# A change to a kernel

A Trainium2 kernel in raw Bass for eight cores. Each change is traced through the code before it is run; then its result is given, and at the end why.

## The inputs

The reference program's inputs, by name, type and shape, before any split over the cores:

~~~text
L0_attn_hidden_states: float32 [16, 2048, 1024]
L0_attn_Wq: float32 [1024, 1024]
L0_attn_bq: float32 [1024]
L0_attn_Wk: float32 [1024, 1024]
L0_attn_bk: float32 [1024]
L0_attn_Wv: float32 [1024, 1024]
L0_attn_bv: float32 [1024]
L0_attn_Wo: float32 [1024, 1024]
L0_attn_bo: float32 [1024]
L0_attn_rel_k: float32 [41, 64]
L0_attn_rel_v: float32 [41, 64]
L0_ffn_rhs: float32 [1024, 1024]
L1_attn_Wq: float32 [256, 1024]
L1_attn_Wk: float32 [256, 1024]
L1_attn_Wv: float32 [1024, 1024]
L1_attn_Wo: float32 [1024, 1024]
L1_attn_gamma: float32 [16]
L1_attn_beta: float32 [16]
L1_ffn_w_gate: float32 [4096, 1024]
L1_ffn_w_up: float32 [4096, 1024]
L1_ffn_w_down: float32 [1024, 4096]
~~~

## The kernel

This version passes the check below. Parts that the changes do not touch are left out, as marked.

~~~python
import numpy as np
import ml_dtypes
from contextlib import ExitStack
import concourse.bass as bass
import concourse.mybir as mybir
from concourse.bass_utils import run_bass_kernel_spmd
F32 = mybir.dt.float32
BF16 = mybir.dt.bfloat16
F8 = mybir.dt.float8e4
ALU = mybir.AluOpType
AT = mybir.ActivationFunctionType
AX = mybir.AxisListType
AP = bass.AP
T, D = 2048, 1024
NCORES = 8
NSEQ = 2
NT = T // 128
NTILE = NSEQ * NT
# ... lines 19 to 35 left out
    def sem(self, name):
        if name not in self.named:
            self.named[name] = self.nc.alloc_semaphore(name=name)
        return self.named[name]
# ... lines 40 to 45 left out
    def sbuf(self, stack, name, shape, dt):
        return stack.enter_context(self.nc.sbuf_tensor(name, shape, dt))
# ... lines 48 to 124 left out
def phase_qkv(pr, t):
    nc, d = pr.nc, pr.d
    with ExitStack() as ps:
# ... lines 128 to 179 left out
        NG = NTILE // 4
        with nc.Block() as blk:
# ... lines 182 to 199 left out
            def sp_prog(s):
# ... lines 201 to 248 left out
                for G in range(NG):
# ... lines 250 to 255 left out
                    for r in range(4):
# ... lines 257 to 265 left out
                        for p in (2 * r, 2 * r + 1):
                            n = G * 8 + p
                            cols = slice(qt * 512, (qt + 1) * 512)
# ... lines 269 to 280 left out
                n = NG * 8
                s.wait_ge(c_bg, 96)
                for i in range(2):
# ... lines 284 to 289 left out
                    s.wait_ge(xq_st[i], 16 * NG // 2)
            blk.sync(sp_prog)
            def pe_prog(pe):
# ... lines 293 to 309 left out
                for G in range(NG):
# ... lines 311 to 336 left out
            def act_prog(a):
                def norm(g):
# ... lines 339 to 344 left out
                    a.activation(xnb[g % 2][:], xt[g % 3][:], AT.Identity, bias=nmr[:, g:g + 1],
                                 scale=rstd[:, g:g + 1]).then_inc(xnb_ok, 1)
# ... lines 347 to 362 left out
                for G in range(NG):
# ... lines 364 to 385 left out
            def dve_prog(v):
# ... lines 387 to 392 left out
                def norm(g):
                    c = slice(g, g + 1)
# ... lines 395 to 397 left out
                    v.tensor_scalar(nmr[:, c], mv[:, 2 * g:2 * g + 1], -1.0, rstd[:, c],
                                    ALU.mult, ALU.mult).then_inc(rstd_ok, 1)
                    v.tensor_scalar(xn[:], xt[g % 3][:], mv[:, 2 * g:2 * g + 1], rstd[:, c], ALU.subtract, ALU.mult)
# ... lines 401 to 403 left out
                    v.tensor_scalar(t["ls0"][:, c], amax[:, c], 1e-12, 1.0 / 127.0, ALU.max, ALU.mult)
# ... lines 405 to 407 left out
                    v.tensor_scalar(xs[:], xn[:], rq[:, c], MAGIC, ALU.mult, ALU.add)
# ... lines 409 to 416 left out
                def rhs_scale():
                    v.drain()
                    v.tensor_scalar(rcol[:, 0:NK], rcol[:, 0:NK], 1e-12, 1.0 / 127.0, ALU.max, ALU.mult)
                    v.drain()
                    v.reciprocal(rcol[:, NK:2 * NK], rcol[:, 0:NK]).then_inc(r_max, 1)
                def rhs_round(k):
# ... lines 423 to 429 left out
                    v.tensor_tensor(rsq[:], rst[q % 2][:], rinv[:], ALU.mult).then_inc(r_use, 1)
# ... lines 431 to 451 left out
                for G in range(NG):
# ... lines 453 to 488 left out
def phase_attn(pr, t):
# ... lines 490 to 502 left out
    FILL0_AT = [-1] * 10 + [k for k in range(5, 16) for _ in range(2)]
    FILL_AT = [k for k in range(31, 39) for _ in range(2)] + [k for k in range(45, 53) for _ in range(2)]
    with ExitStack() as ps:
# ... lines 506 to 525 left out
        sc = [pr.psum(ps, f"b_sc{i}", [128, 1024]) for i in range(2)]
# ... lines 527 to 549 left out
        bd_ok, fin_ok, o_st = pr.sem("b_bd_ok"), pr.sem("b_fin_ok"), pr.sem("b_o_st")
        with nc.Block() as blk:
# ... lines 552 to 595 left out
            def sp_prog(s):
# ... lines 597 to 647 left out
                def inverse(P):
# ... lines 649 to 652 left out
                    if P >= 1:
                        s.wait_ge(fin_ok, 4 * P)
# ... lines 655 to 668 left out
                def store(P):
                    s.wait_ge(fin_ok, 4 * (P + 1))
# ... lines 671 to 711 left out
            def pe_prog(pe):
                def scores(u):
# ... lines 714 to 716 left out
                    q0 = qt * 512
# ... lines 718 to 724 left out
                    kc = slice(ci * 128, ci * 128 + 128)
                    split = min(max(ci * 128 - q0, 0), 512)
                    first = True
                    for tab, a, b in ((k40[i], 0, split), (k0[i], split, 512)):
                        if a < b:
                            for h in range(2):
                                hr = slice(64 * h, 64 * h + 64)
                                ins = pe.matmul(sc[u % 2][:, h * 512 + a:h * 512 + b], tab[hr, kc],
                                                qq[i][hr, q0 + a:q0 + b], start=first, stop=False,
                                                skip_group_check=True, tile_position=(64 * h, 0))
                            first = False
                    for h in range(2):
                        s_ = sc[u % 2][:, h * 512:(h + 1) * 512]
                        tb = tt[i][h]
                        for b in (ci, ci + 1, ci - 1):
# ... lines 740 to 742 left out
                            c = b * 128 - q0
# ... lines 744 to 746 left out
                            elif b == ci + 1:
                                ins = pe.matmul(s_[96:128, c:c + 32], tb[:, base:base + 32], t["ident"][:, 0:32],
                                                start=False, stop=False, skip_group_check=True, tile_position=(0, 96))
                            else:
                                ins = pe.matmul(s_[0:32, c + 96:c + 128], tb[:, base + 160:base + 192],
                                                t["ident"][:, 96:128], start=False, stop=False, skip_group_check=True,
                                                tile_position=(0, 0))
                    ins.then_inc(qk_ok, 1)
                def values(u):
# ... lines 756 to 764 left out
                    for h, dv in ((0, t["dva"]), (1, t["dvb"])):
                        tile = u // 16
                        o_ = oo[2 * (tile % 2) + h]
                        if ci == 0 and h == 0:
# ... lines 769 to 774 left out
                            if qt == 0 and P >= 2:
                                pe.wait_ge(fin_ok, 4 * (P - 1))
# ... lines 777 to 787 left out
                def rel(P, n):
                    i, h, half = P % 2, n // 2, n % 2
                    hr = slice(64 * h, 64 * h + 64)
# ... lines 791 to 798 left out
                    for j in range(8):
                        b = half * 8 + j
                        ins = pe.matmul(relb[n % 2][:, j * NREL:(j + 1) * NREL], qq[i][hr, b * 128:(b + 1) * 128],
                                        t["rkd"][hr, :], start=True, stop=True, tile_position=(64 * h, 0))
# ... lines 803 to 812 left out
                def band(P, qt):
# ... lines 814 to 817 left out
                    if qt >= 2:
                        pe.wait_ge(fin_ok, 4 * P + qt - 1)
# ... lines 820 to 842 left out
            def act_prog(a):
                for u in range(N):
# ... lines 845 to 849 left out
                    a.activation(ex[u % NA][:], sc[u % 2][:], AT.Exp, scale=0.125).then_inc(ex_ok, 1)
            blk.scalar(act_prog)
            def dve_prog(v):
# ... lines 853 to 858 left out
                def fill(P, n):
# ... lines 860 to 864 left out
                    v.scalar_tensor_tensor(tb[:, o:o + 160], t["tmask"][:], rsc[P % 2][:, h * NT + b:h * NT + b + 1], tb[:, o:o + 160],
                                           ALU.mult, ALU.add).then_inc(tf_ok, 1)
# ... lines 867 to 880 left out
                def finish(P, qt):
                    i = P % 2
                    cols = slice(qt * 512, (qt + 1) * 512)
# ... lines 884 to 891 left out
                    v.tensor_tensor(ob[:, cols], of[qt % 2][:], rz[:, cols], ALU.mult).then_inc(fin_ok, 1)
                def evac(tile):
                    P, qt = tile // 4, tile % 4
                    cols = slice(qt * 512, (qt + 1) * 512)
# ... lines 896 to 901 left out
                def scales():
# ... lines 903 to 905 left out
                    v.tensor_scalar(t["swm"][:, 0:3], t["swm"][:, 0:3], 1.0 / (D * INNER), 1e-5, ALU.mult, ALU.max)
# ... lines 907 to 909 left out
                def ternary(m, step):
                    n, j = NW + m, m // (NW // 3)
                    if step == 0:
                        v.wait_ge(wf_ld[n % 2], 16 * (n // 2 + 1))
                        v.tensor_scalar(wf[n % 2][:], wf[n % 2][:], t["sws"][:, j:j + 1], MAGIC, ALU.mult, ALU.add)
# ... lines 915 to 923 left out
                def mask(u):
# ... lines 925 to 931 left out
                    v.tensor_tensor(AP(am[(m - 1) % 3], 0, [[320, 128], [160, 2], [1, hi - lo]]),
                                    AP(ex[u % NA], lo - qt * 512, [[1024, 128], [512, 2], [1, hi - lo]]),
                                    AP(t["amask"], o, [[160, 128], [0, 2], [1, hi - lo]]), ALU.mult).then_inc(mk_ok, 1)
# ... lines 935 to 976 left out
def phase_gate(pr, t):
    nc, d = pr.nc, pr.d
    with ExitStack() as ps:
# ... lines 980 to 995 left out
        NG = NTILE // 4
        with nc.Block() as blk:
            def sp_prog(s):
# ... lines 999 to 1020 left out
                for g in range(NTILE):
# ... lines 1022 to 1026 left out
                    if g % 4 == 3 and g // 4 + 2 < NG:
# ... lines 1028 to 1058 left out
            def act_prog(a):
                for g in range(NTILE):
                    a.wait_ge(g_ev, g + 1)
                    a.activation(gm[g % 2][:], gm[g % 2][:], AT.Silu, scale=t["ls0"][:, g:g + 1]).then_inc(a_ok, 1)
            blk.scalar(act_prog)
            def dve_prog(v):
                v.wait_ge(b_ld, 32)
                def update(g):
# ... lines 1067 to 1070 left out
                    v.tensor_tensor(x1[g % 2][:], sb[g % 2][:], gm[g % 2][:], ALU.mult)
                    v.drain()
                    v.tensor_tensor(x1[g % 2][:], x1[g % 2][:], xt[g % 3][:], ALU.add).then_inc(x_ok, 1)
                for g in range(NTILE):
# ... lines 1075 to 1077 left out
                    v.tensor_tensor(gm[g % 2][:], pG[g % 2][:], rmul[:], ALU.mult).then_inc(g_ev, 1)
# ... lines 1079 to 1082 left out
def phase_lin(pr, t):
    nc, d = pr.nc, pr.d
    with ExitStack() as ps:
        uT = pr.sbuf(ps, "e_uT", [128, 8 * T], BF16)
        v1 = pr.sbuf(ps, "e_v1", [128, NT * NPAIR * 192], BF16)
        one_ok = pr.sem("e_one")
        for sq in range(NSEQ):
            lin_project(pr, t, sq, uT, v1, one_ok)
            lin_attend(pr, t, sq, uT, v1)
def lin_project(pr, t, sq, uT, v1, one_ok):
# ... lines 1093 to 1095 left out
    with ExitStack() as ps:
        wqk = pr.sbuf(ps, f"e_wqk_{sq}", [128, NK * 512], BF16)
        wv = pr.sbuf(ps, f"e_wv_{sq}", [128, NK * D], BF16)
        xt = [pr.sbuf(ps, f"e_x{i}_{sq}", [128, D], F32) for i in range(4)]
        xn = pr.sbuf(ps, f"e_xn_{sq}", [128, D], F32)
        xs = pr.sbuf(ps, f"e_xs_{sq}", [128, D], F32)
        xnb = [pr.sbuf(ps, f"e_xnb{i}_{sq}", [128, D], BF16) for i in range(2)]
        xqb = [pr.sbuf(ps, f"e_xqb{i}_{sq}", [128, D], BF16) for i in range(2)]
        xnT = [pr.sbuf(ps, f"e_xnT{i}_{sq}", [128, D], BF16) for i in range(2)]
        xqT = [pr.sbuf(ps, f"e_xqT{i}_{sq}", [128, NK * 512], BF16) for i in range(2)]
        uc = [pr.sbuf(ps, f"e_uc{i}_{sq}", [128, 512], F32) for i in range(2)]
        us = pr.sbuf(ps, f"e_us_{sq}", [128, 512], F32)
        un = [pr.sbuf(ps, f"e_un{i}_{sq}", [128, 512], F32) for i in range(2)]
        ug = pr.sbuf(ps, f"e_ug_{sq}", [128, 512], F32)
        ub = [pr.sbuf(ps, f"e_ub{i}_{sq}", [128, D], BF16) for i in range(2)]
        st6 = [pr.sbuf(ps, f"e_st{i}_{sq}", [128, 12], F32) for i in range(2)]
        small = pr.sbuf(ps, f"e_small_{sq}", [128, 8 * NT], F32)
        m32 = [pr.sbuf(ps, f"e_m32{i}_{sq}", [128, 32], F32) for i in range(2)]
        v32 = [pr.sbuf(ps, f"e_v32{i}_{sq}", [128, 32], F32) for i in range(2)]
        r32 = [pr.sbuf(ps, f"e_r32{i}_{sq}", [128, 32], F32) for i in range(2)]
# ... lines 1116 to 1118 left out
        pqk = [pr.psum(ps, f"e_pqk{i}_{sq}", [128, 512]) for i in range(2)]
# ... lines 1120 to 1124 left out
        STD, RSTD, NMR, AMAX, RQ = range(5)
# ... lines 1126 to 1136 left out
        with nc.Block() as blk:
            def pool_prog(g_):
# ... lines 1139 to 1142 left out
                for g in range(g0, gend):
                    k = k_of(g)
                    g_.wait_ge(un_ok, k + 1)
                    g_.tensor_tensor(ug[:].rearrange("p (a b) -> p a b", b=16),
                                     un[g % 2][:].rearrange("p (a b) -> p a b", b=16), gam, ALU.mult)
# ... lines 1148 to 1156 left out
            def sp_prog(s):
# ... lines 1158 to 1167 left out
                def queries(qt):
                    s.wait_ge(tu_ev, sq * NT + 4 * qt + 4)
                    s.dma_start(out=d["h_uq"].ap()[:, :, qt * 512:(qt + 1) * 512].rearrange("g p c -> p g c"),
                                in_=uT[:, 0:4 * T].rearrange("p (g c) -> p g c", c=T)[:, :, qt * 512:(qt + 1) * 512]
# ... lines 1172 to 1245 left out
            def act_prog(a):
# ... lines 1247 to 1249 left out
                def norm(g):
# ... lines 1251 to 1253 left out
                    a.activation(xnb[g % 2][:], xt[g % 4][:], AT.Identity, bias=col(NMR, g),
                                 scale=col(RSTD, g)).then_inc(xnb_ok, 1)
# ... lines 1256 to 1266 left out
                def features(g):
                    tl = g - g0
                    a.wait_ge(tu_ok, k_of(g) + 1)
                    a.copy(uT[:].rearrange("p (j c) -> p j c", c=T)[:, :, tl * 128:(tl + 1) * 128],
# ... lines 1271 to 1278 left out
                for g in range(g0, gend):
# ... lines 1280 to 1294 left out
                    a.activation(r32[g % 2][:], v32[g % 2][:], AT.Sqrt, bias=t["cst"][:, 0:1],
                                 scale=1.0 / 16.0).then_inc(sd_ok, 1)
                    if g + 3 < gend:
                        norm(g + 3)
                    if g >= g0 + 2:
                        features(g - 2)
                features(gend - 2)
                features(gend - 1)
            blk.scalar(act_prog)
            def dve_prog(v):
                def stats(g):
                    v.wait_ge(x_ld[g % 4], 16 * ((g - NTILE) // 4 + 1))
                    v.bn_stats(st6[g % 2][:, 0:6], xt[g % 4][:, 0:512])
                    v.bn_stats(st6[g % 2][:, 6:12], xt[g % 4][:, 512:1024])
                    v.drain()
                    v.bn_aggr(mvt[:, 2 * (g - g0):2 * (g - g0) + 2], st6[g % 2][:]).then_inc(mv_ok, 1)
                def norm(g):
                    v.wait_ge(std_ok, g + 1)
                    v.reciprocal(col(RSTD, g), col(STD, g))
                    v.drain()
                    v.tensor_scalar(col(NMR, g), mean(g), -1.0, col(RSTD, g), ALU.mult, ALU.mult).then_inc(rstd_ok, 1)
                    v.tensor_scalar(xn[:], xt[g % 4][:], mean(g), col(RSTD, g), ALU.subtract, ALU.mult)
                    v.drain()
                    v.tensor_reduce(col(AMAX, g), xn[:], AX.X, ALU.max, apply_absolute_value=True)
                    v.drain()
                    ls = t["ls1"][:, g - NTILE:g - NTILE + 1]
                    v.tensor_scalar(ls, col(AMAX, g), 1e-5, 1.0 / 127.0, ALU.max, ALU.mult)
                    v.drain()
                    v.reciprocal(col(RQ, g), ls)
                    v.drain()
                    v.tensor_scalar(xs[:], xn[:], col(RQ, g), MAGIC, ALU.mult, ALU.add)
                    v.drain()
                    if g >= g0 + 2:
                        v.wait_ge(tb_ok, g - 1)
                    v.tensor_scalar(xqb[g % 2][:], xs[:], MAGIC, None, ALU.subtract).then_inc(xqb_ok, 1)
                    v.drain()
                for g in range(g0, g0 + 3):
                    stats(g)
                for g in range(g0, g0 + 3):
                    norm(g)
                for g in range(g0, gend):
                    k = k_of(g)
                    v.wait_ge(pj_ok, k + 1)
                    v.tensor_reduce(m32[g % 2][:], pqk[g % 2][:].rearrange("p (a b) -> p a b", b=16), AX.X, ALU.add)
                    v.drain()
                    v.tensor_scalar(m32[g % 2][:], m32[g % 2][:], 1.0 / 16.0, None, ALU.mult)
                    v.drain()
                    v.tensor_tensor(uc[g % 2][:].rearrange("p (a b) -> p a b", b=16),
                                    pqk[g % 2][:].rearrange("p (a b) -> p a b", b=16),
                                    AP(m32[g % 2], 0, [[32, 128], [1, 32], [0, 16]]), ALU.subtract).then_inc(uc_ok, 1)
                    if g + 3 < gend:
                        stats(g + 3)
                    v.wait_ge(us_ok, k + 1)
                    if k >= 2:
                        v.wait_ge(sd_ok, k - 1)
                    v.tensor_reduce(v32[g % 2][:], us[:].rearrange("p (a b) -> p a b", b=16), AX.X, ALU.add).then_inc(v_ok, 1)
                    if g + 3 < gend:
                        norm(g + 3)
                    v.wait_ge(sd_ok, k + 1)
                    v.reciprocal(r32[g % 2][:], r32[g % 2][:])
                    v.drain()
                    if k >= 2:
                        v.wait_ge(ub_ok, k - 1)
                    v.tensor_tensor(un[g % 2][:].rearrange("p (a b) -> p a b", b=16),
                                    uc[g % 2][:].rearrange("p (a b) -> p a b", b=16),
                                    AP(r32[g % 2], 0, [[32, 128], [1, 32], [0, 16]]), ALU.mult).then_inc(un_ok, 1)
                    v.drain()
            blk.vector(dve_prog)
def lin_attend(pr, t, sq, uT, v1):
    nc, d = pr.nc, pr.d
    GRP = [(qt, g) for qt in range(4) for g in range(4)]
    NG = len(GRP)
    NS = 4 * NG
    NST = NG - 4
    b0, s0, q0 = sq * NG, sq * NS, sq * NST
    KF = 2048 + 256
    with ExitStack() as ps:
        A = [pr.sbuf(ps, f"f_a{i}_{sq}", [128, 2048], BF16) for i in range(3)]
        e4 = [pr.sbuf(ps, f"f_e{i}_{sq}", [128, 2048], F32) for i in range(3)]
        w2 = pr.sbuf(ps, f"f_w2_{sq}", [128, NK * D], BF16)
        kf = [w2[:, i * KF:(i + 1) * KF] for i in range(2)]
# ... lines 1376 to 1385 stand in the diff
        o1 = pr.sbuf(ps, f"f_o1_{sq}", [128, NK * T], BF16)
        s1 = [A[i][:, 0:D] for i in range(2)]
        sc = pr.psum(ps, f"f_sc_{sq}", [128, 2048])
        oo = pr.psum(ps, f"f_oo_{sq}", [128, 2048])
        w_ld = pr.sem("f_wld")
        uk_ld, kf_v, kf_p, kd_ok = pr.sems("f_ukld", 4), pr.sem("f_kfv"), pr.sem("f_kfp"), pr.sem("f_kd_ok")
        Sa_ok, Sd_ok = pr.sem("f_Sa_ok"), pr.sem("f_Sd_ok")
        q_ld, qf_ok, qd_ok = pr.sems("f_qld", 2), pr.sem("f_qf_ok"), pr.sem("f_qd_ok")
        qa_ok, qb_ok, sa_ok, sb_ok = pr.sem("f_qa_ok"), pr.sem("f_qb_ok"), pr.sem("f_sa_ok"), pr.sem("f_sb_ok")
        ma_ok, mb_ok, ava_ok, avb_ok = pr.sem("f_ma_ok"), pr.sem("f_mb_ok"), pr.sem("f_ava_ok"), pr.sem("f_avb_ok")
# ... lines 1396 to 1401 stand in the diff
            if tl >= 2:
                e.wait_ge(kd_ok, 12 * sq + tl - 1)
            W, ko, uo = NK * D, (tl % 2) * KF, 2 * KF + (tl % 4) * 512
            e.tensor_tensor(AP(w2, ko, [[W, 128], [128, 16], [16, 8], [1, 16]]),
                            AP(w2, uo, [[W, 128], [32, 16], [0, 8], [1, 16]]),
                            AP(w2, uo, [[W, 128], [32, 16], [1, 8], [1, 16]]), ALU.mult)
            e.tensor_tensor(AP(w2, ko + 2048, [[W, 128], [16, 16], [1, 16]]),
                            AP(w2, uo, [[W, 128], [32, 16], [1, 16]]),
                            AP(w2, uo + 8, [[W, 128], [32, 16], [1, 16]]), ALU.mult).then_inc(sem, 1)
        with nc.Block() as blk:
# ... lines 1412 to 1419 stand in the diff
                    for h0, r0 in ((0, 0), (1, 64)):
                        ins = g.tensor_tensor(
                            AP(o1, r0 * NK * T + 2 * gr * T + qt * 512, [[NK * T, 64], [T, 2], [1, 512]]),
                            AP(e4[n % 3], r0 * 2048 + h0 * 512, [[2048, 64], [1024, 2], [1, 512]]),
                            AP(rz[n % 2], r0 * 1024, [[1024, 64], [512, 2], [1, 512]]), ALU.mult)
                    ins.then_inc(fin_ok, 1)
            blk.gpsimd(pool_prog)
            def sp_prog(s):
                def keys(tl):
                    if tl >= 4:
                        s.wait_ge(kd_ok, 12 * sq + tl - 3)
                    s.dma_start(out=uk[tl % 4], in_=d["h_uk"].ap()[tl]).then_inc(uk_ld[tl % 4], 16)
                def queries(n):
                    if not 4 <= n < NG:
                        return
                    qt, gr = GRP[n]
# ... lines 1436 to 1448 stand in the diff
                    b = b0 + n
                    s.wait_ge(ev_a, b + 1)
                    s.wait_ge(ev_d, b + 1)
                    for r0, h0 in ((64, 0), (0, 1)):
                        s.dma_start(out=AP(d["h_z1"].ap().tensor, (b * 4 + h0) * 512, [[0, 1], [1024, 2], [1, 512]]),
                                    in_=e4[n % 3][r0:r0 + 1, :].rearrange("p (a b c) -> p a b c", b=2, c=512)[:, :, h0, :]
                                    ).then_inc(z_wr, 16)
                    s.wait_ge(z_wr, 32 * (b + 1))
                    if n >= 2:
                        s.wait_ge(zr_ok, b - 1)
                    s.dma_start(out=zc[n % 2][:], in_=AP(d["h_z1"].ap().tensor, b * 2048, [[16, 128], [1, 16]])
                                ).then_inc(z_ld, 16)
                def inverses(n):
                    b = b0 + n
                    s.wait_ge(zr_ok, b + 1)
                    s.dma_start(out=AP(d["h_rz1"].ap().tensor, b * 2048, [[16, 128], [1, 16]]), in_=zr[n % 2][:]
                                ).then_inc(zr_wr, 16)
                    s.wait_ge(zr_wr, 16 * (b + 1))
                    if n >= 2:
                        s.wait_ge(fin_ok, b - 1)
                    for h0 in range(2):
                        s.dma_start(out=rz[n % 2][64 * h0:64 * h0 + 64, :].rearrange("p (a c) -> p a c", c=512),
                                    in_=AP(d["h_rz1"].ap().tensor, (b * 4 + h0) * 512, [[0, 64], [1024, 2], [1, 512]])
                                    ).then_inc(rz_ld[n % 2], 16)
                for tl in range(12):
                    keys(tl)
                s.wait_ge(kd_ok, 12 * sq + 12)
                s.dma_start(out=w2[:], in_=d["h_wo2"].ap()).then_inc(w_ld, 16)
                for n in range(NG):
                    queries(n + 2)
                    if n >= 1:
                        sums(n - 1)
                    if n >= 2:
                        inverses(n - 2)
                sums(NG - 1)
                inverses(NG - 2)
                inverses(NG - 1)
                for tl in range(NT):
                    k = sq * NT + tl
                    s.wait_ge(wp_ev, k + 1)
                    s.dma_start(out=d["h_s1"].ap()[sq, tl * 128:(tl + 1) * 128, :], in_=s1[tl % 2]).then_inc(s_st[tl % 2], 16)
                for i in range(2):
                    s.wait_ge(s_st[i], 16 * (NT // 2) * (sq + 1))
            blk.sync(sp_prog)
            def pe_prog(pe):
                def build(tl):
                    if tl % 3 == 2:
                        pe.wait_ge(kf_p, 4 * sq + tl // 3 + 1)
                    else:
                        pe.wait_ge(kf_v, 8 * sq + 2 * (tl // 3) + tl % 3 + 1)
                    if tl in (4, 8):
                        pe.wait_ge(Sa_ok, 3 * sq + tl // 4)
                        pe.wait_ge(Sd_ok, 3 * sq + tl // 4)
                    k_ = kf[tl % 2]
                    for g in range(4):
                        for r in range(4):
                            h = 4 * g + r
                            v_ = v1[:, (tl * NPAIR + h // 2) * 192 + 64 * (r % 2):(tl * NPAIR + h // 2) * 192 + 64 * (r % 2) + 128]
                            pe.matmul(sc[:, h * 128:(h + 1) * 128], k_[:, h * 128:(h + 1) * 128], v_,
                                      start=(tl == 0 and r == 0), stop=False, skip_group_check=True)
                        for r in range(4):
                            h = 4 * g + r
                            v_ = v1[:, (tl * NPAIR + h // 2) * 192 + 64 * (r % 2):(tl * NPAIR + h // 2) * 192 + 64 * (r % 2) + 128]
                            ins = pe.matmul(oo[32 * r:32 * r + 16, g * 128:(g + 1) * 128],
                                            k_[:, 2048 + h * 16:2048 + (h + 1) * 16], v_, start=(tl == 0 and g == 0),
                                            stop=False, skip_group_check=True, tile_position=(0, 32 * r))
                    ins.then_inc(kd_ok, 1)
                def scores(n, ci, hb):
                    qt, g = GRP[n]
                    i = 4 * n + ci
                    j = ci * 128
                    if i >= 1:
                        pe.wait_ge((sa_ok, sb_ok)[hb], s0 + i)
# ... lines 1522 to 1533 stand in the diff
                    m = n - 4
                    pe.wait_ge(qf_ok, q0 + m + 1)
                    pe.wait_ge((ev_a, ev_d)[hb], b0 + n)
                    for r in (2 * hb, 2 * hb + 1):
                        h = 4 * g + r
                        pe.matmul(oo[:, r * 512:(r + 1) * 512], S[qt - 1][:, h * 128:(h + 1) * 128],
                                  left[m % 2][:, r * 512:(r + 1) * 512], start=True, stop=False, skip_group_check=True)
                    for r in (2 * hb, 2 * hb + 1):
                        ins = pe.matmul(oo[:, r * 512:(r + 1) * 512], S8[qt - 1][32 * r:32 * r + 16, g * 128:(g + 1) * 128],
                                        q8[m % 2][32 * r:32 * r + 16, :], start=False, stop=False, skip_group_check=True,
                                        tile_position=(32 * r, 0))
                    if hb == 1:
                        ins.then_inc(qd_ok, 1)
                def values(n, ci, hb):
                    qt, g = GRP[n]
                    i = 4 * n + ci
                    j = ci * 128
                    pe.wait_ge((ma_ok, mb_ok)[hb], s0 + i + 1)
                    if ci == 0 and qt == 0 and n >= 1:
                        pe.wait_ge((ev_a, ev_d)[hb], b0 + n)
                    for r in (2 * hb, 2 * hb + 1):
                        o = ((4 * qt + ci) * NPAIR + 2 * g + r // 2) * 192 + 64 * (r % 2)
                        ins = pe.matmul(oo[:, r * 512 + j:(r + 1) * 512], v1[:, o:o + 128],
                                        A[i % 3][:, r * 512 + j:(r + 1) * 512], start=(ci == 0 and qt == 0), stop=False,
                                        skip_group_check=True)
                    ins.then_inc((ava_ok, avb_ok)[hb], 1)
                if sq >= 1:
                    pe.wait_ge(wp_ev, sq * NT)
                    pe.wait_ge(ev_d, b0)
                for tl in range(12):
                    build(tl)
                for i in range(NS + 1):
                    for hb in range(2):
                        if i < NS:
                            scores(i // 4, i % 4, hb)
                        if i >= 1:
                            if (i - 1) % 4 == 0 and i - 1 >= 16:
                                past((i - 1) // 4, hb)
                            values((i - 1) // 4, (i - 1) % 4, hb)
                pe.wait_ge(w_ld, 16 * (sq + 1))
                for tl in range(NT):
                    k_ = sq * NT + tl
                    if tl % 4 == 0:
                        pe.wait_ge(fin_ok, b0 + tl + 4)
                    if tl >= 2:
                        pe.wait_ge(wp_ev, k_ - 1)
                    for hf in range(2):
                        for k in range(NK):
                            ins = pe.matmul(sc[:, (tl % 2) * 1024 + hf * 512:(tl % 2) * 1024 + (hf + 1) * 512],
                                            o1[:, k * T + tl * 128:k * T + (tl + 1) * 128],
                                            w2[:, k * D + hf * 512:k * D + (hf + 1) * 512],
                                            start=(k == 0), stop=(k == NK - 1))
                    ins.then_inc(wp_ok, 1)
            blk.tensor(pe_prog)
            def act_prog(a):
                def evac(n):
                    a.wait_ge(ava_ok, s0 + 4 * n + 4)
                    if n >= 3:
                        a.wait_ge(fin_ok, b0 + n - 2)
                    a.copy(e4[n % 3][:, 0:1024], oo[:, 0:1024]).then_inc(ev_a, 1)
                for c in range(3):
                    a.wait_ge(kd_ok, 12 * sq + 4 * c + 4)
                    a.activation(S[c][:, 0:1024], sc[:, 0:1024], AT.Copy, scale=t["fsc"][:, 0:1]).then_inc(Sa_ok, 1)
                for i in range(NS):
                    n, ci = i // 4, i % 4
                    j = ci * 128
                    for hb, ok, av, sem in ((0, qa_ok, ava_ok, sa_ok), (1, qb_ok, avb_ok, sb_ok)):
                        a.wait_ge(ok, s0 + i + 1)
                        if i >= 3:
                            a.wait_ge(av, s0 + i - 2)
                        cols = slice(hb * 1024, (hb + 1) * 1024)
                        a.activation(A[i % 3][:, cols].rearrange("p (r c) -> p r c", c=512)[:, :, j:512],
                                     sc[:, cols].rearrange("p (r c) -> p r c", c=512)[:, :, j:512],
                                     AT.Square).then_inc(sem, 1)
                        if hb == 0 and ci == 0 and n >= 1:
                            evac(n - 1)
                evac(NG - 1)
                for tl in range(NT):
                    k = sq * NT + tl
                    a.wait_ge(wp_ok, k + 1)
                    if tl >= 2:
                        a.wait_ge(s_st[tl % 2], 16 * (sq * NT // 2 + tl // 2))
                    a.copy(s1[tl % 2], sc[:, (tl % 2) * 1024:(tl % 2 + 1) * 1024]).then_inc(wp_ev, 1)
            blk.scalar(act_prog)
            def dve_prog(v):
                def inverse(n):
                    b = b0 + n
                    v.wait_ge(z_ld, 16 * (b + 1))
                    v.tensor_scalar(zc[n % 2][:], zc[n % 2][:], 6.4e-9, None, ALU.add)
                    v.drain()
                    if n >= 2:
                        v.wait_ge(zr_wr, 16 * (b - 1))
                    v.reciprocal(zr[n % 2][:], zc[n % 2][:]).then_inc(zr_ok, 1)
                def evac(n):
                    v.wait_ge(avb_ok, s0 + 4 * n + 4)
                    if n >= 3:
                        v.wait_ge(fin_ok, b0 + n - 2)
                    v.tensor_copy(e4[n % 3][:, 1024:2048], oo[:, 1024:2048]).then_inc(ev_d, 1)
                def state(c):
                    v.wait_ge(kd_ok, 12 * sq + 4 * c + 4)
                    v.tensor_scalar(S[c][:, 1024:2048], sc[:, 1024:2048], t["fsc"][:, 0:1], None, ALU.mult)
                    for r in range(4):
                        rows = slice(32 * r, 32 * r + 16)
                        ins = v.tensor_scalar(S8[c][rows, :], oo[rows, 0:512], 4.0, None, ALU.mult)
                    ins.then_inc(Sd_ok, 1)
                def query_features(n):
# ... lines 1640 to 1646 stand in the diff
                for c in range(3):
                    for tl in range(4 * c, 4 * c + 4):
                        if tl % 3 < 2:
                            key_features(v, tl, kf_v)
                    state(c)
                for i in range(NS):
                    n, ci = i // 4, i % 4
                    j = ci * 128
                    for hb, done, sem in ((0, sa_ok, ma_ok), (1, sb_ok, mb_ok)):
                        half = A[i % 3][:, hb * 1024:(hb + 1) * 1024].rearrange("p (r c) -> p r c", c=512)[:, :, j:j + 128]
                        v.wait_ge(done, s0 + i + 1)
                        v.tensor_tensor(half, half, tri, ALU.mult).then_inc(sem, 1)
                    if ci == 0 and n >= 1:
                        evac(n - 1)
                    if ci == 1 and 4 <= n + 1 < NG:
                        query_features(n + 1)
                    if ci == 3 and n >= 1:
                        inverse(n - 1)
                evac(NG - 1)
                inverse(NG - 1)
            blk.vector(dve_prog)
def phase_ffn(pr, t):
    nc, d = pr.nc, pr.d
    NC_ = INNER // 512
    FLIP0 = 2
    with ExitStack() as ps:
        wg = pr.sbuf(ps, "g_wg", [128, NK * INNER], F8)
        wu = pr.sbuf(ps, "g_wu", [128, NK * INNER], F8)
        wd = pr.sbuf(ps, "g_wd", [128, NK * INNER], F8)
        xqT = [pr.sbuf(ps, f"g_xq{i}", [128, NK * 512], BF16) for i in range(2)]
        x1 = [pr.sbuf(ps, f"g_x1{i}", [128, D], F32) for i in range(2)]
        s1 = [pr.sbuf(ps, f"g_s1{i}", [128, D], BF16) for i in range(2)]
        sg = [pr.sbuf(ps, f"g_sg{i}", [128, 512], F32) for i in range(3)]
        gu = pr.sbuf(ps, "g_gu", [128, INNER], F32)
        hq = [pr.sbuf(ps, f"g_hq{i}", [128, INNER], BF16) for i in range(2)]
        hT = pr.sbuf(ps, "g_hT", [128, INNER], BF16)
        g1 = pr.sbuf(ps, "g_g1", [128, D], F32)
        ot = [pr.sbuf(ps, f"g_o{i}", [128, D], F32) for i in range(2)]
        sga = pr.sbuf(ps, "g_sga", [128, NTILE], F32)
        sua = pr.sbuf(ps, "g_sua", [128, NTILE], F32)
        am2 = pr.sbuf(ps, "g_am2", [128, NTILE], F32)
        hs = pr.sbuf(ps, "g_hs", [128, NTILE], F32)
        qs = pr.sbuf(ps, "g_qs", [128, NTILE], F32)
        ds = pr.sbuf(ps, "g_ds", [128, NTILE], F32)
        pgu = [pr.psum(ps, f"g_pgu{i}", [128, 512]) for i in range(4)]
        pt = [pr.psum(ps, f"g_pt{i}", [128, D], BF16) for i in range(2)]
        pd = pr.psum(ps, "g_pd", [128, D])
        gu_ld, wd_ld = pr.sems("g_guld", 4), pr.sem("g_wdld")
        quarter = lambda a, n: a.rearrange("p (k c) -> p k c", c=INNER)[:, :, n * 1024:(n + 1) * 1024]
        xq_ld, x_ld, o_st = pr.sems("g_xqld", 2), pr.sems("g_xld", 2), pr.sems("g_ost", 2)
        sc_ok = pr.sem("g_sc_ok")
        gt_ok, up_ok, sg_ok, gu_ok = pr.sem("g_gt_ok"), pr.sem("g_up_ok"), pr.sem("g_sg_ok"), pr.sem("g_gu_ok")
        qs_ok, rd_ok, hq_ok = pr.sem("g_qs_ok"), pr.sem("g_rd_ok"), pr.sem("g_hq_ok")
        tp_ok, tp_a, tp_d, dn_ok, g1_ok, ot_ok = (pr.sem("g_tp_ok"), pr.sem("g_tp_a"), pr.sem("g_tp_d"),
                                                  pr.sem("g_dn_ok"), pr.sem("g_g1_ok"), pr.sem("g_ot_ok"))
        with nc.Block() as blk:
            def sp_prog(s):
                def group(G):
                    if G >= 2:
                        s.wait_ge(up_ok, NC_ * 4 * (G - 1))
                    s.dma_start(out=xqT[G % 2][:].rearrange("p (k c) -> p k c", c=512),
                                in_=d["h_xq1"].ap()[G // 4, :, :, (G % 4) * 512:(G % 4 + 1) * 512]).then_inc(xq_ld[G % 2], 16)
                def tile(g):
                    rows = slice((g % NT) * 128, (g % NT + 1) * 128)
                    if g >= 2:
                        s.wait_ge(ot_ok, g - 1)
                    s.dma_start(out=x1[g % 2][:], in_=d["h_x1"].ap()[g // NT, rows, :]).then_inc(x_ld[g % 2], 16)
                    s.dma_start(out=s1[g % 2][:], in_=d["h_s1"].ap()[g // NT, rows, :]).then_inc(x_ld[g % 2], 16)
                group(0)
                for part in range(4):
                    for w_, n in ((wg, "h_wg8"), (wu, "h_wu8")):
                        s.dma_start(out=quarter(w_[:], part), in_=quarter(d[n].ap(), part)).then_inc(gu_ld[part], 16)
                s.dma_start(out=wd[:], in_=d["h_wd8"].ap()).then_inc(wd_ld, 16)
                group(1)
                tile(0)
                tile(1)
                for g in range(NTILE):
                    s.wait_ge(ot_ok, g + 1)
                    s.dma_start(out=d["out"].ap()[g // NT, (g % NT) * 128:(g % NT + 1) * 128, :],
                                in_=ot[g % 2][:]).then_inc(o_st[g % 2], 16)
# ... lines 1727 to 1784 left out
            def act_prog(a):
# ... lines 1786 to 1790 left out
                def close(g):
# ... lines 1792 to 1794 left out
                    a.activation(g1[:], pd[:], AT.Silu, scale=ds[:, g:g + 1]).then_inc(g1_ok, 1)
                a.wait_ge(sc_ok, 1)
                for g in range(NTILE):
                    for c in range(NC_):
# ... lines 1799 to 1802 left out
                        a.activation(sg[n % 3][:], pgu[(2 * n) % 4][:], AT.Silu, scale=sga[:, g:g + 1]).then_inc(sg_ok, 1)
# ... lines 1804 to 1806 left out
                    a.activation(gu[:], gu[:], AT.Identity, scale=qs[:, g:g + 1], bias=t["cst"][:, 1:2]).then_inc(rd_ok, 1)
# ... lines 1808 to 1813 left out
            def dve_prog(v):
# ... lines 1815 to 1819 left out
                def close(g):
# ... lines 1821 to 1824 left out
                    v.tensor_tensor(ot[g % 2][:], g1[:], s1[g % 2][:], ALU.mult)
                    v.drain()
                    v.tensor_tensor(ot[g % 2][:], ot[g % 2][:], x1[g % 2][:], ALU.add).then_inc(ot_ok, 1)
                v.tensor_scalar(sga[:], t["ls1"][:], t["swm"][:, 0:1], None, ALU.mult)
                v.tensor_scalar(sua[:], t["ls1"][:], t["swm"][:, 1:2], None, ALU.mult).then_inc(sc_ok, 1)
                v.drain()
                for g in range(NTILE):
                    c1 = slice(g, g + 1)
                    for c in range(NC_):
# ... lines 1834 to 1838 left out
                        v.tensor_tensor(gu[:, c * 512:(c + 1) * 512], pgu[(2 * n + 1) % 4][:], sg[n % 3][:],
                                        ALU.mult).then_inc(gu_ok, 1)
# ... lines 1841 to 1845 left out
                    v.tensor_tensor(am2[:, c1], am2[:, c1], sua[:, c1], ALU.mult)
                    v.drain()
                    v.tensor_scalar(ds[:, c1], am2[:, c1], 1e-5, 1.0 / 127.0, ALU.max, ALU.mult)
# ... lines 1849 to 1851 left out
                    v.tensor_tensor(qs[:, c1], hs[:, c1], sua[:, c1], ALU.mult).then_inc(qs_ok, 1)
                    v.tensor_scalar(ds[:, c1], ds[:, c1], t["swm"][:, 2:3], None, ALU.mult)
# ... lines 1854 to 1866 left out
    pr = Prog(nc, st)
# ... lines 1868 to 1918 left out
~~~

## The check

Each version is built for the chip and then run in the instruction-level simulator with its race detector on. The run must end, and the outputs must be finite and agree with the reference within bounds. A version can fail by a data race, a semaphore race, a deadlock, NaN or inf, wrong values, a read of memory that it has not written, or a refusal by the build. The simulator fills memory that was never written with NaN and refuses most reads of bytes that still belong to an earlier tile.

## Change 1, to the kernel above

~~~diff
--- before.py
+++ after.py
@@ -1376,10 +1376,12 @@
         uk = [w2[:, 2 * KF + i * 512:2 * KF + (i + 1) * 512] for i in range(4)]
         S = [pr.sbuf(ps, f"f_S{i}_{sq}", [128, 2048], BF16) for i in range(3)]
         S8 = [pr.sbuf(ps, f"f_S8{i}_{sq}", [128, 512], BF16) for i in range(3)]
-        lr = pr.sbuf(ps, f"f_lr_{sq}", [128, 8192], BF16)
+        lr = pr.sbuf(ps, f"f_lr_{sq}", [128, 6144], BF16)
         left = [lr[:, i * 2048:(i + 1) * 2048] for i in range(2)]
-        right = [lr[:, 4096 + i * 2048:4096 + (i + 1) * 2048] for i in range(2)]
+        right = lr[:, 4096:6144]
         q8 = [pr.sbuf(ps, f"f_q8{i}_{sq}", [128, 512], BF16) for i in range(2)]
+        hm = pr.sbuf(ps, f"f_hm_{sq}", [128, 4], BF16)
+        kz = [pr.sbuf(ps, f"f_kz{i}_{sq}", [128, 512], BF16) for i in range(3)]
         zc = [pr.sbuf(ps, f"f_zc{i}_{sq}", [128, 16], F32) for i in range(2)]
         zr = [pr.sbuf(ps, f"f_zr{i}_{sq}", [128, 16], F32) for i in range(2)]
         rz = [pr.sbuf(ps, f"f_rz{i}_{sq}", [128, 1024], F32) for i in range(2)]
@@ -1396,6 +1398,7 @@
         ev_a, ev_d = pr.sem("f_ev_a"), pr.sem("f_ev_d")
         z_wr, z_ld, zr_ok, zr_wr, rz_ld, fin_ok = (pr.sem("f_z_wr"), pr.sem("f_z_ld"), pr.sem("f_zr_ok"),
                                                    pr.sem("f_zr_wr"), pr.sems("f_rz_ld", 2), pr.sem("f_fin_ok"))
+        hm_ok, kz_ok = pr.sem("f_hm_ok"), pr.sem("f_kz_ok")
         wp_ok, wp_ev, s_st = pr.sem("f_wp_ok"), pr.sem("f_wp_ev"), pr.sems("f_s_st", 2)
         def key_features(e, tl, sem):
             e.wait_ge(uk_ld[tl % 4], 16 * (3 * sq + tl // 4 + 1))
@@ -1412,8 +1415,27 @@
             def pool_prog(g):
                 for tl in range(2, 12, 3):
                     key_features(g, tl, kf_p)
+                def spread(i):
+                    if i >= NS:
+                        return
+                    qt, gr = GRP[i // 4]
+                    if i >= 3:
+                        g.wait_ge(qb_ok, s0 + i - 2)
+                    o = (4 + gr) * T + qt * 512 + (i % 4) * 128
+                    g.tensor_tensor(kz[i % 3][:].rearrange("p (r c) -> p r c", c=128),
+                                    AP(uT, o, [[8 * T, 128], [0, 4], [1, 128]]),
+                                    AP(hm, 0, [[4, 128], [1, 4], [0, 128]]), ALU.mult).then_inc(kz_ok, 1)
+                g.memset(hm[:], 0.0).then_inc(hm_ok, 1)
+                g.wait_ge(hm_ok, 5 * sq + 1)
+                for r in range(4):
+                    g.memset(hm[32 * r:32 * r + 32, r:r + 1], 1.0).then_inc(hm_ok, 1)
+                g.wait_ge(hm_ok, 5 * sq + 5)
+                for i in range(3):
+                    spread(i)
                 for n, (qt, gr) in enumerate(GRP):
                     b = b0 + n
+                    for i in range(4 * n + 3, 4 * n + 7):
+                        spread(i)
                     g.wait_ge(ev_a, b + 1)
                     g.wait_ge(ev_d, b + 1)
                     g.wait_ge(rz_ld[n % 2], 32 * (8 * sq + n // 2 + 1))
@@ -1436,13 +1458,15 @@
                     m = n - 4
                     if m >= 2:
                         s.wait_ge(qd_ok, q0 + m - 1)
+                    if m >= 1:
+                        s.wait_ge(qf_ok, q0 + m)
                     uq = d["h_uq"].ap().tensor
                     o = gr * 128 * T + qt * 512
                     for r in range(4):
                         c = slice(r * 512, (r + 1) * 512)
                         s.dma_start(out=left[m % 2][:, c], in_=AP(uq, o + 32 * r * T, [[0, 8], [T, 16], [1, 512]])
                                     ).then_inc(q_ld[m % 2], 16)
-                        s.dma_start(out=right[m % 2][:, c], in_=AP(uq, o + 32 * r * T, [[T, 8], [T, 16], [1, 512]])
+                        s.dma_start(out=right[:, c], in_=AP(uq, o + 32 * r * T, [[T, 8], [T, 16], [1, 512]])
                                     ).then_inc(q_ld[m % 2], 16)
                     s.dma_start(out=q8[m % 2][0:112, :], in_=AP(uq, o + 8 * T, [[T, 112], [1, 512]])).then_inc(q_ld[m % 2], 16)
                 def sums(n):
@@ -1522,12 +1546,11 @@
                     elif hb == 0:
                         pe.wait_ge(Sa_ok, 3 * (sq + 1))
                         pe.wait_ge(Sd_ok, 3 * (sq + 1))
+                    if hb == 0:
+                        pe.wait_ge(kz_ok, s0 + i + 1)
                     for r in (2 * hb, 2 * hb + 1):
-                        rows = slice(32 * r, 32 * r + 32)
-                        ins = pe.matmul(sc[:, r * 512 + j:(r + 1) * 512],
-                                        uT[rows, (4 + g) * T + qt * 512 + j:(4 + g) * T + qt * 512 + j + 128],
-                                        uT[rows, g * T + qt * 512 + j:g * T + (qt + 1) * 512], start=True, stop=True,
-                                        tile_position=(32 * r, 0))
+                        ins = pe.matmul(sc[:, r * 512 + j:(r + 1) * 512], kz[i % 3][:, r * 128:(r + 1) * 128],
+                                        uT[:, g * T + qt * 512 + j:g * T + (qt + 1) * 512], start=True, stop=True)
                     ins.then_inc((qa_ok, qb_ok)[hb], 1)
                 def past(n, hb):
                     qt, g = GRP[n]
@@ -1640,7 +1663,7 @@
                     qt, g = GRP[n]
                     m = n - 4
                     v.wait_ge(q_ld[m % 2], 16 * 9 * (NST // 2 * sq + m // 2 + 1))
-                    v.tensor_tensor(left[m % 2], left[m % 2], right[m % 2], ALU.mult)
+                    v.tensor_tensor(left[m % 2], left[m % 2], right, ALU.mult)
                     v.tensor_tensor(q8[m % 2][0:112, :], q8[m % 2][0:112, :], uT[0:112, g * T + qt * 512:g * T + (qt + 1) * 512],
                                     ALU.mult).then_inc(qf_ok, 1)
                 tri = AP(t["tri"], 0, [[128, 128], [0, 2], [1, 128]])
~~~

### Trace

1. The diff, hunk by hunk.
 - Buffers: `lr` shrinks from 8192 to 6144 BF16 columns, `right` becomes one slot, and `hm` [128,4] and three `kz` [128,512] are added.
 - Semaphores: `hm_ok`, `kz_ok`.
 - Pool: `spread(i)`, five memsets on `hm`, and a new position for spreads inside the `GRP` loop.
 - SP `queries`: a wait on `qf_ok`, and loads into the single `right`.
 - PE `scores`: a wait on `kz_ok`; each matmul contracts 128 rows of `uT` with `kz[i % 3]` instead of a 32-row tile.
 - DVE `query_features`: reads `right`.

2. Space. `lr` gives back 2048 × 2 = 4096 bytes per partition. `kz` takes 3 × 1024 and `hm` takes 8, so 3080 bytes. The total falls.

3. Is `hm` written before it is read? The first memset covers all 128 rows and increments `hm_ok` to 5·sq+1. Pool waits on that value, then four memsets write rows 32r to 32r+31, column r, taking it to 5·sq+5, which is waited on before `spread(0)`. Column r is 1 on quadrant r and 0 elsewhere. The Trainium skill warns that consecutive Pool instructions are not a barrier between the Q7 cores; both dependences here have semaphore waits. This closes.

4. Operands of `spread`: `uT`, `hm` and `kz` all lie in SBUF, which GpSimd may access, and each access starts at partition 0. For i=0, `o = 4*T`, the same key columns that the removed slice used. Multiplying by the column of `hm` leaves only quadrant r in block r of `kz`, so the 128-row product with `uT[:, g*T...]` equals the old 32-row product. All 128 rows of `uT` are filled in `lin_project` by `features`, which copies with `[:, :, ...]`. Values hold.

5. Can a `kz` slot be overwritten under a matmul? `spread(3)` waits `qb_ok >= s0+1`, the increment of the hb=1 matmul of step 0. PE matmuls complete in program order, so the hb=0 reads are done too. Step 63 waits for s0+61, step 60's increment. No race. PE's `kz_ok >= s0+i+1` counts 64 increments per `sq`, equal to NS, so s0=64 for sq=1 agrees.

6. Single `right`. `queries` for m=1 waits `qf_ok >= q0+1`, which is incremented by the second `tensor_tensor` of block m=0; is the first one, which reads `right`, finished by then? Vector is an in-order queue, and the second operation's semaphore follows its completion behind the first. The waited feature is that of block n+1 at SP iteration n, issued by DVE at step 4n+1. No cycle is seen within SP and DVE alone.

7. Pool's new position in the schedule. Before the loop, spreads 0, 1, 2 are issued. For n=0, `range(4*n+3, 4*n+7)` issues 3, 4, 5, 6. Then Pool executes `g.wait_ge(ev_a, b+1)`, `g.wait_ge(ev_d, b+1)` and `g.wait_ge(rz_ld[n % 2], 32 * (8*sq + n//2 + 1))`. At this point `kz_ok` reaches at most s0+7. Question: does anything needed for `rz_ld[0] >= 32` lie beyond step 6?

8. The `ev_a`, `ev_d` waits for n=0. ACT runs `evac(0)` at step 4 after its hb=0 activation; DVE runs it at step 4. Both need scores up to step 4 and values up to step 3, and PE issues these in its iteration 4. `kz` 4 is available, so these two waits pass.

9. The `rz_ld` wait. Only `inverses(n)` increments `rz_ld`. The SP loop is `queries(n + 2)`, then `sums(n - 1)` if n≥1, then `inverses(n - 2)` if n≥2. So `inverses(0)` stands in SP iteration 2, behind `queries(4)` (m=0, no `qf_ok` wait) and behind `sums(1)`. SP executes waits in program order, so `inverses(0)` cannot be reached before `sums(1)` passes.

10. `sums(1)` with sq=0 has b=1: `s.wait_ge(ev_a, 2)` and `s.wait_ge(ev_d, 2)`. The second `ev_a` increment is `evac(1)`, which ACT executes only when `hb == 0 and ci == 0 and n >= 1` with n=2, that is at step i=8, after the hb=0 activation of that step. That activation waits `qa_ok >= 9`, the increment of `scores(2, 0, 0)`.

11. PE at step 8 must wait `kz_ok >= 9`, and already at step 7 `kz_ok >= 8`. Pool has issued spreads 0 to 6, giving 7. Spread 7 is the first of `range(7, 11)` in Pool's n=1 trip, behind the `rz_ld[0]` wait.

12. Does an escape exist? The cycle is: Pool (n=0) waits `rz_ld[0]`; SP waits `ev_a >= 2` in `sums(1)`; ACT waits `qa_ok` at step 7; PE waits `kz_ok >= 8`; Pool would supply it only later. PE has no alternative path, since `scores(7)` comes first in its iteration 7, and no other printed line increments `kz_ok` or `rz_ld`. `evac(1)` also needs `ava_ok >= 8`, the values of step 7, so it could not come earlier in any case. The earlier code had no PE wait on Pool in `scores`, so PE could run past step 8 while Pool waited for the inverse. The lookahead needed is through step 8, and the new one ends at step 6.

13. Rest of the path up to there. The Pool `key_features` calls precede the memsets and keep their `kd_ok` order. PE's `build` does not depend on `kz_ok`. Nothing in steps 2 to 6 fails earlier.

14. Weighing: masking, slot reuse and the single `right` slot close on their waits. The wait cycle of steps 9 to 12 does not depend on timing and is met in the first sequence at n=0. The forecast is a hang.

Verdict before the run: it deadlocks (chance of passing: 3 in 100).

### Result

The version deadlocked.

~~~text
DeadlockException: Deadlock detected!
simulate(): machine quiescent with 5 timeline(s) still parked — deadlock:
  Core 0: PL waits for SP, SP waits for ACT, ACT waits for PE, PE waits for PL.
  Core 0: PL is stuck at I-28201 (EventSemaphore, just before kernel.py:1443): f_rz_ld0 (Sem209) is 0 and must be >= 32. SP I-28441 (DMACopy, kernel.py:1494) would add 16, but comes 9 instructions after I-28432, where SP is stuck; 31 more instructions would add to it.
  Core 0: SP is stuck at I-28432 (EventSemaphore, just before kernel.py:1477): f_ev_a (Sem203) is 1 and must be >= 2. ACT I-30499 (TensorCopy, kernel.py:1616) would add 1, but comes 10 instructions after I-30489, where ACT is stuck; 30 more instructions would add to it.
  Core 0: ACT is stuck at I-30489 (EventSemaphore, just before kernel.py:1628): f_qa_ok (Sem195) is 7 and must be >= 8. PE I-29276 (Matmult, kernel.py:1552) would add 1, but comes 2 instructions after I-29274, where PE is stuck; 120 more instructions would add to it.
  Core 0: PE is stuck at I-29274 (EventSemaphore, just before kernel.py:1552): f_kz_ok (Sem213) is 7 and must be >= 8. PL I-28205 (TensorTensor, kernel.py:1425) would add 1, but comes 4 instructions after I-28201, where PL is stuck; 120 more instructions would add to it.
  Core 0: DVE is stuck at I-31000 (EventSemaphore, just before kernel.py:1681): f_sa_ok (Sem197) is 7 and must be >= 8. ACT I-30491 (Activation, kernel.py:1628) would add 1, but comes 2 instructions after I-30489, where ACT is stuck; 120 more instructions would add to it.
~~~

## Trying a fix

Steps 9 to 12 found this cycle. `f_rz_ld0` 0 of 32 is Pool's stop at n=0, `f_ev_a` 1 of 2 is `sums(1)`, `f_qa_ok` and `f_kz_ok` 7 of 8 mark step 7. Later `queries(n + 4)` needs step 4n+9, so spreads must lead through it.

~~~diff
--- before.py
+++ after.py
@@ -1431,9 +1431,9 @@
                     g.memset(hm[32 * r:32 * r + 32, r:r + 1], 1.0).then_inc(hm_ok, 1)
                 g.wait_ge(hm_ok, 5 * sq + 5)
-                for i in range(3):
+                for i in range(6):
                     spread(i)
                 for n, (qt, gr) in enumerate(GRP):
                     b = b0 + n
-                    for i in range(4 * n + 3, 4 * n + 7):
+                    for i in range(4 * n + 6, 4 * n + 10):
                         spread(i)
                     g.wait_ge(ev_a, b + 1)
~~~

Spread 4n+9 now precedes the wait for `inverses(n)`, covering `evac(n + 1)` at step 4n+8 and the `qf_ok` and `qd_ok` waits at step 4n+9. Its own slot wait needs only scores of step 4n+6, which do not need the finish of block n. All 64 spreads still occur once and three slots suffice. The risk is a second fault in values or races that the hang hid. Chance of passing: 88 in 100.

The patched version failed with a data race.

~~~text
RaceCondition: Serialization hazard (Pool instruction with Q7 core 4 reading SBUF partitions 64-79 then Pool instruction with Q7 core 0 reading SBUF partitions 64-79): the earlier instruction is Pool instruction #600 and engine Pool is only synchronized with Pool instructions through #599 when the current instruction issues; two Q7 cores both reading, or both writing, the same 16 SBUF partitions at the same time can corrupt data and hang the Pool engine (seen on trn2 hardware). Make the Pool engine wait for the earlier instruction's completion before it issues the current one.
Earlier instruction:
I-28204 :  PL TensorTensor out=[dt.bfloat16@f_kz0_0_set:[[512, 128], [1, 512]]] in=[dt.bfloat16@e_uT_set+12416:[[16384, 128], [0, 4], [1, 128]], dt.bfloat16@f_hm_0_set:[[4, 128], [1, 4], [0, 128]]] op=AluOpType.mult  update:S[f_kz_ok]++1
Current instruction:
[cut]
~~~

### A second try, on top of the first

The first fault is gone: Pool passed the `f_rz_ld0` wait of n=0. The earlier instruction writes `kz[0]` from `uT` offset 12416 = 6*2048 + 128, so it is `spread(9)`. It starts at partition 0, where core 4 has partitions 64-79. The current instruction is cut, but the next Pool compute in `GRP` order reading 64-79 with core 0 is the `r0 = 64` half of the finish. The change put spreads beside those halves, with no wait for their completion. The reverse order has the same slip: the finish of block n-1 is followed by the spreads of block n. A wait on `kz_ok` before the finish and one on `fin_ok` before the spreads cover both directions; the `hm` memsets already have theirs.

~~~diff
--- before.py
+++ after.py
@@ -1435,6 +1435,9 @@
                 for n, (qt, gr) in enumerate(GRP):
                     b = b0 + n
+                    if n >= 1:
+                        g.wait_ge(fin_ok, b)
                     for i in range(4 * n + 6, 4 * n + 10):
                         spread(i)
+                    g.wait_ge(kz_ok, s0 + min(4 * n + 10, NS))
                     g.wait_ge(ev_a, b + 1)
                     g.wait_ge(ev_d, b + 1)
~~~

Before block n exactly b0+n finishes are issued, which is `b`. After its spreads `kz_ok` can reach s0+4n+10, capped at the 64 spreads of a sequence. Both waits count only Pool's own issued work, so neither can close a cycle, and later increments come after the waits. The halves starting at 0 and 64 keep their former order. Remaining risks are a value fault or a race elsewhere that no run has reached. Chance of passing: 88 in 100.

The patched version passed the check.

The pass confirms both repairs together in the simulator, and the patched version was not run on a chip. Spreads now lead far enough, and the self-waits order spreads against the `r0 = 64` finishes. The `fin_ok` wait was not tested alone. Given up is overlap between Pool's spreads and finishes across its cores. Full-row `scores`, three `kz` slots and the single `right` all stay. No further place to mend shows in the printed lines.

## Why change 1 failed

The Pool scaling stood in the passing kernel too; there PE's `scores` had no wait on a semaphore that Pool increments, so PE could run ahead of it. The rule comes from the code's in-order waits: a producer must issue, before it blocks, all that the chain to its own release consumes. The Trainium skill's page on debugging hangs lists unsatisfiable semaphore waits as a cause, so a chip would hang as well (not run).

The second fault has its own rule. Pool counts its cores from the operand's start partition, so instructions that start at 0 and at 64 give partitions 64-79 to different cores, and program order does not separate these. Before the change the `GRP` loop held no 128-partition Pool instruction.

The trace in hindsight. The forecast of a hang was right, and steps 7 to 12 decided it, step 11 above all. Step 12's bound, through step 8, is the one for n=0; for blocks 1 to 11 the waits in `queries(n + 4)`, on `qf_ok` and from block 2 also on `qd_ok`, raise it to step 4n+9. Step 3 applied the Q7 rule to `hm` only, and the trace did not ask it of the spreads beside the `r0 = 64` halves; the hang hid that race. Step 4 leans in part on left-out lines, since the source of the copy into `uT` is not printed. What steps 3 to 6 closed is code that the patched version keeps, so the simulator accepts it; the chip is not settled by that.

To carry over. When an engine that already blocks late in a pipeline is also made the producer of an early stage, count how many items it issues before each blocking wait, not only the first, and compare that with how many the chain satisfying that wait consumes. On Pool, also compare the start partitions of the new instructions with those of their neighbours, in both orders.
